# A change to a kernel

A Trainium2 kernel in raw Bass. Each change is traced through the code before it is run; then its result is given, and at the end why.

## The inputs

From the reference program:

~~~python
kernel_name = 'mk_hybrid_d1_jaxref_r8_591ad9'
~~~

The reference program's inputs, by name, type and shape:

~~~text
L0_attn_a_hidden_states: float32 [8, 512, 128]
L0_attn_a_ln_weight: float32 [128]
L0_attn_a_ln_bias: float32 [128]
L0_attn_a_k_weight: float32 [512, 128]
L0_attn_a_q_weight: float32 [512, 128]
L0_attn_a_bias: float32 [128]
L0_attn_b_w_qkv: float32 [384, 128]
L0_attn_b_w_out: float32 [128, 128]
L0_ffn_gate_w: float32 [128, 8]
L0_ffn_gate_b: float32 [8]
L0_ffn_w1: float32 [8, 128, 512]
L0_ffn_b1: float32 [8, 512]
L0_ffn_w2: float32 [8, 512, 128]
L0_ffn_b2: float32 [8, 128]
L0_ffn_ws1: float32 [128, 512]
L0_ffn_bs1: float32 [512]
L0_ffn_ws2: float32 [512, 128]
L0_ffn_bs2: float32 [128]
~~~

## The kernel

This version passes the check below. Parts that the changes do not touch are left out, as marked.

~~~python
from contextlib import ExitStack
import numpy as np
import concourse.bass as bass
from concourse import mybir
ALU = mybir.AluOpType
ACT = mybir.ActivationFunctionType
F32 = mybir.dt.float32
F16 = mybir.dt.float16
BF16 = mybir.dt.bfloat16
U32 = mybir.dt.uint32
I32 = mybir.dt.int32
AX = mybir.AxisListType
RMAX = bass.bass_isa.ReduceOp.max
P = 128
LN_EPS = 1e-5
HEADS, HEAD_DIM = 16, 8
E = 8
TPG = 4
GT = TPG * P
HB = 4
X_SCALE = 1024.0
# ... lines 22 to 32 left out
def wait(engine, semaphore, value):
    if isinstance(value, int) and value <= 0:
        return
    engine.wait_ge(semaphore, value)
def settle(engine, passed):
    engine.sem_inc(passed, 1)
def steps(engine, count, unroll, parts, table=None):
# ... lines 40 to 42 left out
    def straight(s):
        for lag, part in parts:
            u = s - lag
            if 0 <= u < count:
                part(u, u // unroll, u % unroll, *(table(u, 1) if table else ()))
# ... lines 48 to 53 left out
    with engine.Fori(0, loops) as i:
        known = {}
        for k in range(unroll):
            for lag, part in parts:
                c = (k - lag) % unroll
                h = i + (first + k - lag - c) // unroll
                if table and k - lag not in known:
                    known[k - lag] = table(i * unroll + (first + k - lag), 1)[0]
# ... lines 62 to 67 stand in the diff
    NG = B * S // GT
    NT = NG * TPG
# ... lines 70 to 75 left out
    HT = NT // 2
    PADS = E + SPARE
    NA = 2 * NG
    EARLY = 4
# ... lines 80 to 84 left out
    with ctx:
        def sb(name, shape, dt=F32):
            return ctx.enter_context(nc.sbuf_tensor(name, shape, dt))
        def sem(name):
            return ctx.enter_context(nc.semaphore(name))
        X = sb("X", [P, NT, D])
# ... lines 91 to 93 left out
        carved = [0]
        def carve(shape):
            n = int(np.prod(shape))
            ap = big[:, carved[0]:carved[0] + n]
            carved[0] += n
            names = "abcd"[:len(shape)]
            sizes = dict(zip(names, shape))
            return ap.rearrange(f"p ({' '.join(names)}) -> p {' '.join(names)}", **sizes)
        QT = sb("QT", [P, TOK])
        XT = QT[:].bitcast(F16).rearrange("p (g c t) -> p g c t", g=NG, c=2)
# ... lines 104 to 106 left out
        WQKV, WQKVT = sb("WQKV", [P, 3, D]), sb("WQKVT", [P, 3 * D])
        WO, WOT = sb("WO", [P, D]), sb("WOT", [P, D])
# ... lines 109 to 114 left out
        LNW, LNB = sb("LNW", [P, 1]), sb("LNB", [P, 1])
        ABIAS = sb("ABIAS", [P, D])
        ident, onesf = sb("ident", [P, P]), sb("onesf", [P, P])
        identh, identb = sb("identh", [P, P], F16), sb("identb", [P, P], BF16)
        onesb, before = sb("onesb", [P, P], BF16), sb("before", [P, P], BF16)
        mask = sb("mask", [P, D + HEADS])
# ... lines 121 to 131 left out
        peaks = sb("peaks", [P, 2, NG])
# ... lines 133 to 138 stand in the diff
        XN = quarters[:, 0:2 * GT].rearrange("p (r t d) -> p r t d", r=2, t=TPG)
        XTF = quarters[:, 2 * GT:4 * GT].rearrange("p (r t) -> p r t", r=2)
        YSQ = quarters[:, 4 * GT:6 * GT].rearrange("p (r t) -> p r t", r=2)
        RN = quarters[:, 6 * GT:8 * GT].rearrange("p (r t) -> p r t", r=2)
        SC, RR = sb("SC", [P, 4, 1024]), sb("RR", [P, 4, 1024])
        SS, RX = sb("SS", [P, 2, TPG]), sb("RX", [P, 2, TPG])
        junk = sb("junk", [P, TPG, D])
        XR = quarters.bitcast(F16).rearrange("p (t n) -> p t n", t=NT)
# ... lines 147 to 150 left out
        parts_at = carved[0]
        XNG = carve([2, TPG, D])
        carved[0] = parts_at
# ... lines 154 to 162 left out
        DD, TH = sb("DD", [P, NT]), sb("TH", [P, NT])
# ... lines 164 to 172 left out
        routing_at = carved[0]
# ... lines 174 to 179 stand in the diff
        TAIL = carve([RING * RS_TILES * (ROW - 2 * P) // 2]).bitcast(F16).rearrange("p (u r n) -> p u r n", u=RING,
# ... lines 181 to 183 left out
        HL3 = HLF.rearrange("p r n -> p (r n)")[:, 0:3 * HB * RU].rearrange("p (u n) -> p u n", u=3)
# ... lines 185 to 199 stand in the diff
        PC = [ctx.enter_context(nc.psum_tensor(f"PC{i}", [P, 512], F32)) for i in range(2)]
# ... lines 201 to 206 left out
        a_read = [sem(f"a_read{i}") for i in range(2)]
        b_read = [sem(f"b_read{i}") for i in range(2)]
        c_read = [sem(f"c_read{i}") for i in range(2)]
        per = NG // 2
        USES = [("setup", (0, 0), (1, 1), (1, 0)),
                ("query", (0, 0), (per, per), (per, per)),
                ("score", (NA // 2, NA // 2), (0, 0), (0, 0)),
# ... lines 214 to 225 stand in the diff
            g0 = NG // 2 * half
            return [(lag, lambda g, h, k, part=part: part(g0 + g, h, k, "ab"[half])) for lag, part in parts]
        def used(ring, part, slot):
            n = 0
            for name, *rings in USES:
                if name == part:
                    return n
                n += rings["ABC".index(ring)][slot]
            raise ValueError(part)
        def read(ring, part, slot, n):
            return used(ring, part, slot) + n + 1
        names = """x_first x_second kw_loaded small_loaded w1_loaded w2_loaded consts_made
# ... lines 238 to 250 left out
            rh_ready gelu_done rhh_ready rhl_ready ro_ready dst_ready out_done
# ... lines 252 to 258 stand in the diff
        CONSTS, SCALE_STEPS, TABLE_STEPS, SMALL = 31, 10, 14, 10
        def roots(norm):
            return norm + 2
        xt_turned = [s[f"xt_turned{i}"] for i in range(RING)]
        tail_loaded = [s[f"tail_loaded{i}"] for i in range(RING)]
        yg_loaded = [s[f"yg_loaded{i}"] for i in range(4)]
# ... lines 265 to 353 left out
        def _(pool):
# ... lines 355 to 399 left out
            def power(dst, src, n):
                return pool.tensor_tensor(out=dst, in0=src, in1=halfneg[:].to_broadcast([P, n]), op=ALU.pow)
# ... lines 402 to 419 left out
            def x_scale(n, h, k):
# ... lines 421 to 429 left out
                power(RX[:, slot, :], RX[:, slot, :], TPG).then_inc(s["rx_ready"], 1)
# ... lines 431 to 434 left out
            pool.iota(pad_rows[:, :, :, AT_DEST:AT_GATE].bitcast(I32),
# ... lines 436 to 453 stand in the diff
                    settle(pool, s["pool_passed"])
# ... lines 455 to 460 left out
        def _(act):
            def root(n):
                act.wait_ge(s["var_ready"], n)
                act.activation(EST[:], VA[:], ACT.Abs_reciprocal_sqrt).then_inc(s["root_ready"], 1)
# ... lines 465 to 527 left out
            for n in range(NA + 5):
                for lag, part in ((0, angle), (2, sixth), (0, angle_square), (5, value_squares)):
                    u = n - lag
# ... lines 531 to 560 stand in the diff
                    settle(act, s["act_passed"])
                    act.activation(XR[:, bass.ds(g * TPG, TPG), 0:D], XNG[:, k, :, :], ACT.Copy,
                                   scale=X_SCALE).then_inc(s["xh_ready"], 1)
                def turn(g, h, k, half):
                    n = layer * NG + g
                    act.wait_ge(s["xt_ready"], n + 1)
                    act.activation(XT[:, bass.ds(g, 1), :, :].rearrange("p a c t -> p (a c t)"),
                                   PBk[k][:].bitcast(F16), ACT.Copy).then_inc(b_read[k], 1)
                def shared_gelu(n, h, k, early=False):
                    if isinstance(n, int) and n < EARLY and not early:
                        return
                    m = layer * NA + n
                    act.wait_ge(s["h1_ready"], m + 1)
                    wait(act, s["hl_ready"], m - 3)
                    for b in range(2):
                        col = E * HB + 2 * (k % 2) + b
# ... lines 577 to 583 stand in the diff
                wait(act, s["xl_ready"], layer * NG)
# ... lines 585 to 597 stand in the diff
# ... lines 598 to 600 left out
                    act.activation(CT[:, slot, :, :].rearrange("p t c -> p (t c)"),
                                   PBk[slot][:].bitcast(BF16)[0:KB, 0:GT], ACT.Copy).then_inc(b_read[slot], 1)
# ... lines 603 to 618 left out
        def _(pe):
# ... lines 620 to 656 left out
            def value(n, h, k):
# ... lines 658 to 661 left out
                wait(pe, c_read[slot], used("C", "value", slot) + h)
# ... lines 663 to 666 left out
# ... lines 667 to 720 stand in the diff
                    wait(pe, b_read[k], used("B", gp, k) + h)
                    t16 = PBk[k][:].bitcast(F16)
# ... lines 723 to 728 left out
                    last.then_inc(s["xt_ready"], 1)
                def gate(g, h, k, half):
# ... lines 731 to 736 stand in the diff
                            last = pe.matmul(PC[k][:, t * E:(t + 1) * E], x, GS[:, w, :],
                                             start=(i == 0), stop=(i == 3))
                    last.then_inc(s["gate_ready"], 1)
                sp_ = f"shared{layer}"
# ... lines 741 to 753 left out
                if layer == 0:
# ... lines 755 to 769 stand in the diff
                    g, slot = 2 * h + k // 2, k // 2
                    pe.wait_ge(s["cb_parts"], (2 * layer + g // (NG // 2) + 1) * GATE_STEPS)
                    wait(pe, b_read[slot], used("B", sp_, slot) + h)
                    for t in range(TPG):
                        last = pe.transpose(PBk[slot][:].bitcast(BF16)[0:KB, t * P:(t + 1) * P],
                                            CB6[:, g * TPG + t, :], identb[:])
                    last.then_inc(s["cbt_ready"], 1)
# ... lines 777 to 829 left out
        def _(dve):
# ... lines 831 to 833 left out
            def bn(norm, g):
                for t in range(TPG):
                    last = dve.bn_stats(BN[:, bass.ds(g * TPG + t, 1), :].rearrange("p a n -> p (a n)"),
                                        tile_rows(g * TPG + t))
                last.then_inc(s["bn_done"], 1)
# ... lines 839 to 874 left out
            def normalise_to(rows, g):
                for t in range(TPG):
                    last = dve.tensor_scalar(rows[:, t, :], tile_rows(g * TPG + t),
                                             MEAN[:, bass.ds(g * TPG + t, 1)], RS[:, bass.ds(g * TPG + t, 1)],
                                             ALU.subtract, ALU.mult)
                last.then_inc(s["xn_done"], 1)
# ... lines 881 to 1007 left out
            def add_values(n, h, k):
# ... lines 1009 to 1017 left out
                last.then_inc(c_read[slot], 1)
                dve.wait_ge(c_read[slot], read("C", "value", slot, h))
                settle(dve, s["dve_passed"])
                bn(1, g)
            steps(dve, NA, 4, [(3, ninth), (0, third), (7, add_values)])
# ... lines 1023 to 1075 stand in the diff
                    settle(dve, s["dve_passed"])
                    normalise_to(XNG[:, k, :, :], g)
                def lo_part(g, h, k, half):
                    n = layer * NG + g
                    dve.wait_ge(s["xh_ready"], n + 1)
                    dve.scalar_tensor_tensor(XR[:, xg(g), D:2 * D], XNG[:, k, :, :], X_SCALE,
                                             XR[:, xg(g), 0:D], ALU.mult,
                                             ALU.subtract).then_inc(s["xl_ready"], 1)
                def logits(g, h, k, half):
                    n = layer * NG + g
                    dve.wait_ge(s["gate_ready"], n + 1)
                    dve.scalar_tensor_tensor(
                        LG[:, xg(g), :], PC[k][:, 0:TPG * E].rearrange("p (t e) -> p t e", t=TPG), INVG,
# ... lines 1089 to 1095 stand in the diff
                        n[0] += 1
                        several[-1].then_inc(s["route_step"], 1)
                        dve.wait_ge(s["route_step"], n[0])
# ... lines 1099 to 1105 stand in the diff
                    step(dve.tensor_tensor(OH[:, 0, :, :], lg, each(MX, 0), ALU.is_equal))
# ... lines 1107 to 1131 left out
                    dve.tensor_tensor(PADF[:], EX[:, :, HT - 1], tiles[:, :, HT - 1],
                                      ALU.add).then_inc(c_read[0], 1)
                    dve.wait_ge(s["places_ready"], done)
# ... lines 1135 to 1141 stand in the diff
                        ins = dve.tensor_reduce(SLF[:, mine, c], SLT[:, c, :, :], AX.X, ALU.add)
# ... lines 1143 to 1231 left out
                def later_table(n, h, k):
# ... lines 1233 to 1248 stand in the diff
                    dve.wait_ge(tail_loaded[k], 16 * (turns(layer, k) + h + 1))
# ... lines 1250 to 1262 left out
                def routed_out(u, h, k):
# ... lines 1264 to 1268 left out
                    dve.scalar_tensor_tensor(YT[:, k, :, :],
                                             down_out(k).rearrange("p (r d) -> p r d", r=RS_TILES), INV2,
# ... lines 1271 to 1294 stand in the diff
        "L0_ffn_ws2", "L0_ffn_bs2"]
def kernel(**inputs):
# ... lines 1297 to 1300 left out
    for name in _INS:
        a = np.ascontiguousarray(inputs[name])
        arrays[f"in_{name}"] = a
        args.append(nc.dram_tensor(f"in_{name}", a.shape, mybir.dt.from_np(a.dtype),
# ... lines 1305 to 1310 left out
~~~

## The check

Each version is built for the chip and then run in the instruction-level simulator with its race detector on. The run must end, and the outputs must be finite and agree with the reference within bounds. A version can fail by a data race, a semaphore race, a deadlock, NaN or inf, wrong values, a read of memory that it has not written, or a refusal by the build. The simulator fills memory that was never written with NaN and refuses most reads of bytes that still belong to an earlier tile.

## Change 1, to the kernel above

~~~diff
--- before.py
+++ after.py
@@ -62,6 +62,29 @@
                 part(h * unroll + c, h, c, *([known[k - lag]] if table else ()))
     for s in range(first + loops * unroll, count + most):
         straight(s)
+def straight(count, parts):
+    for n in range(count + max(lag for lag, _ in parts)):
+        for lag, part in parts:
+            if 0 <= n - lag < count:
+                part(n - lag)
+LIN_ORDER = ((1, "state"), (2, "project"), (3, "gate_turn"), (0, "turn_x"), (1, "out"), (0, "kv"), (0, "q"),
+             (3, "gate"), (1, "turn_out"))
+LIN_RING = {"kv": "A", "out": "A", "turn_out": "A", "turn_x": "B", "state": "B", "gate_turn": "B",
+            "q": "C", "project": "C", "gate": "C"}
+def lin_turns(groups):
+    used, turn = {}, {}
+    def take(what, g, ring, slot):
+        turn[what, g] = used.get((ring, slot), 0)
+        used[ring, slot] = turn[what, g] + 1
+    for n in range(groups + max(lag for lag, _ in LIN_ORDER)):
+        for lag, what in LIN_ORDER:
+            g = n - lag
+            if 0 <= g < groups:
+                if (what, g) == ("project", groups // 2 + 1):
+                    for slot in range(2):
+                        take("route", slot, "C", slot)
+                take(what, g, LIN_RING[what], g % 2)
+    return turn
 def build(nc, x_in, ln_w, ln_b, k_w, q_w, a_bias, w_qkv, w_out, gate_w, gate_b,
           w1, b1, w2, b2, ws1, bs1, ws2, bs2, out):
     B, S, D = x_in.shape
@@ -133,6 +156,7 @@
         kss, krs = sb("kss", [P, HB]), sb("krs", [P, HB])
         BN = sb("BN", [P, NT, 6])
         MEAN, VAR = sb("MEAN", [P, NT]), sb("VAR", [P, NT])
+        MV = sb("MV", [P, NT, 2])
         RS, VA, VB, EST = (sb(n, [P, NT]) for n in ("RS", "VA", "VB", "EST"))
         PB = sb("PB", [P, 2, HB, GT])
         quarters = PB[:].rearrange("p r b t -> p (r b t)")
@@ -174,6 +198,7 @@
         LG, MX = carve([NT, E]), carve([NT, 2])
         OH, CB2, EX, PLACE = carve([2, HT, E]), carve([2, HT, E]), carve([E, HT]), carve([HT, E])
         SLT = CB2
+        routing_end = carved[0]
         assert carved[0] <= NA * 1024, carved[0]
         carved[0] = routing_at
         XT2 = carve([RING * RU]).bitcast(F16).rearrange("p (u c t) -> p u c t", u=RING, c=2)
@@ -185,15 +210,18 @@
         DG = sb("DG", [P, RING, RS_TILES, 2], U32)
         YG = RR
         assert carved[0] <= NA * 1024, carved[0]
-        carved[0] = parts_at
-        QF, KF = carve([2, GT]), carve([2, TPG, D])
+        carved[0] = parts_at + 2 * TPG * D
         QP, KP = carve([2, GT]), carve([2, TPG, D])
-        QM, KM = YSQ, RN
+        QF, KF = QP, KP
         VF = carve([2, TPG, D + 1])
         KVM = carve([2, D + HEADS])
+        OT = carve([2, GT])
+        assert carved[0] <= routing_at, (carved[0], routing_at)
+        carved[0] = routing_end
         NRM, RNR = carve([2, TPG, HEADS]), carve([2, TPG, HEADS])
         OB2 = carve([2, TPG, D])
-        OT = carve([2, GT])
+        LXN = SC[:, 0, :].rearrange("p (r t d) -> p r t d", r=2, t=TPG)
+        LXT, QM, KM = (SC[:, i, :].rearrange("p (r t) -> p r t", r=2) for i in (1, 2, 3))
         assert carved[0] <= NA * 1024, carved[0]
         PA = [ctx.enter_context(nc.psum_tensor(f"PA{i}", [P, 1024], F32)) for i in range(2)]
         PBk = [ctx.enter_context(nc.psum_tensor(f"PB{i}", [P, 512], F32)) for i in range(2)]
@@ -214,12 +242,28 @@
                 ("value", (0, 0), (0, 0), (per, per))]
         for layer in range(2):
             if layer:
-                USES.append(("linear", (3 * per, 3 * per), (2 * per, 2 * per), (2 * per, 2 * per)))
-            for half in "ab":
-                USES += [(f"gate{layer}{half}", (0, 0), (per // 2,) * 2, (per // 2,) * 2),
-                         (f"route{layer}{half}", (0, 0), (0, 0), (1, 1))]
+                USES.append(("linear", (3 * per, 3 * per), (3 * per, 3 * per), (3 * per + 1, 3 * per + 1)))
+                USES.append((f"route{layer}b", (0, 0), (0, 0), (1, 1)))
+            else:
+                for half in "ab":
+                    USES += [(f"gate{layer}{half}", (0, 0), (per // 2,) * 2, (per // 2,) * 2),
+                             (f"route{layer}{half}", (0, 0), (0, 0), (1, 1))]
             USES += [(f"shared{layer}", (NA // 2, NA // 2), (per, per), (per, per)),
                      (f"routed{layer}", (0, 0), (0, 0), (0, 0))]
+        lin_turn = lin_turns(NG)
+        def route_free(layer, half, slot):
+            if (layer, half) == (1, 0):
+                return lin_free("route", slot)
+            return used("C", f"route{layer}{'ab'[half]}", slot)
+        norm_turn = {}
+        for n in range(NG + 2):
+            for lag, norm in ((0, 2), (2, 3)):
+                if 0 <= n - lag < NG:
+                    norm_turn[norm, n - lag] = len(norm_turn)
+        def lin_free(what, g):
+            return used(LIN_RING.get(what, "C"), "linear", g % 2) + lin_turn[what, g]
+        def lin_read(what, g):
+            return lin_free(what, g) + 1
         def turns(layer, k):
             return layer * (-(-(UNITS - k) // RING))
         def of_half(half, *parts):
@@ -252,7 +296,8 @@
             result_stored0 result_stored1 result_stored2 result_stored3 result_stored4 result_stored5
             yg_loaded0 yg_loaded1 yg_loaded2 yg_loaded3 x_moe1 x_moe
             l_xt l_q_ready l_kv_ready l_qe l_ke l_qf l_kf l_vf
-            l_state l_kvm l_out l_nrm l_rnr l_ot l_fin ones_made stored""".split()
+            l_state l_kvm l_out l_nrm l_rnr l_ot l_fin ones_made stored
+            aggr_done eps_added root_made shift_made l_xn g_xn""".split()
         s = {n: sem(n) for n in names}
         ROUTE_STEPS = 17
         GATE_STEPS = 5
@@ -436,18 +481,36 @@
                       pattern=[[RU, PADS], [P, RS_TILES], [0, 1]], base=2 * TOK,
                       channel_multiplier=1).then_inc(s["pads_made"], 1)
             for layer in range(2):
-                if layer:
-                    pool.wait_ge(s["x_moe"], 1)
-                    pool.memset(VF[:, :, :, D:D + 1], 1.0).then_inc(s["ones_made"], 1)
-                def scatter(g, h, slot):
+                def scatter(g, h, slot, tiles=range(TPG)):
                     pool.wait_ge(s["rows_ready"], layer * NG + g + 1)
                     settle(pool, s["pool_passed"])
-                    for t in range(TPG):
+                    for t in tiles:
                         for c in range(2):
                             pool.indirect_dma_start(
                                 routed, bass.IndirectOffsetOnAxis(ap=SLQ[:, slot, t, c:c + 1], axis=0),
                                 XHL[:, slot, t, c, :].bitcast(I32), None).then_inc(scattered[slot], 16)
-                steps(pool, NG, 4, [(0, scatter)])
+                if layer:
+                    pool.wait_ge(s["x_moe"], 1)
+                    pool.memset(VF[:, :, :, D:D + 1], 1.0).then_inc(s["ones_made"], 1)
+                    def group_root(g, norm):
+                        pool.wait_ge(s["eps_added"], norm_turn[norm, g] + 1)
+                        power(RS[:, g * TPG:(g + 1) * TPG], VA[:, g * TPG:(g + 1) * TPG],
+                              TPG).then_inc(s["root_made"], 1)
+                    for n in range(NG):
+                        group_root(n, 2)
+                        if 0 <= n - 2 < NG - 3:
+                            if n == NG - 1:
+                                scatter(0, 0, 0, range(2))
+                            group_root(n - 2, 3)
+                    scatter(0, 0, 0, range(2, TPG))
+                    group_root(NG - 2, 3)
+                    scatter(1, 0, 1, range(2))
+                    group_root(NG - 1, 3)
+                    scatter(1, 0, 1, range(2, TPG))
+                    for g in range(2, NG):
+                        scatter(g, g // 4, g % 4)
+                else:
+                    steps(pool, NG, 4, [(0, scatter)])
                 def store_results(u, h, k):
                     n = layer * UNITS + u
                     pool.wait_ge(s["out_done"], n + 1)
@@ -531,30 +594,6 @@
                     if 0 <= u < NA:
                         part(u, u // 4, u % 4)
             for layer in range(2):
-                if layer:
-                    root(roots(2))
-                    def lin_exp(g, h, k):
-                        act.wait_ge(s["l_kv_ready"], g + 1)
-                        wait(act, s["l_kf"], g - 1)
-                        kv = PA[k][:].rearrange("p (t c) -> p t c", t=TPG)
-                        act.activation(KM[:, k, :].rearrange("p (t d) -> p t d", t=TPG), kv[:, :, 0:D],
-                                       ACT.Exp).then_inc(s["l_ke"], 1)
-                        act.activation(KP[:, k, :, :], kv[:, :, 0:D], ACT.Relu).then_inc(s["l_ke"], 1)
-                        wait(act, s["l_state"], g - 1)
-                        act.activation(VF[:, k, :, 0:D], kv[:, :, D:2 * D], ACT.Copy).then_inc(a_read[k], 1)
-                        act.wait_ge(s["l_q_ready"], g + 1)
-                        wait(act, s["l_qf"], g - 1)
-                        act.activation(QM[:, k, :], PC[k][:], ACT.Exp).then_inc(s["l_qe"], 1)
-                        act.activation(QP[:, k, :], PC[k][:], ACT.Relu).then_inc(c_read[k], 1)
-                    def lin_turn_out(g, h, k):
-                        act.wait_ge(s["l_ot"], g + 1)
-                        wait(act, s["l_fin"], g - 1)
-                        act.activation(OT[:, k, :], PA[k][:, 0:GT], ACT.Copy).then_inc(a_read[k], 1)
-                    def lin_turn_x(g, h, k):
-                        act.wait_ge(s["l_xt"], g + 1)
-                        wait(act, s["l_q_ready"], g - 1)
-                        act.activation(XTF[:, k, :], PBk[k][:], ACT.Copy).then_inc(b_read[k], 1)
-                    steps(act, NG, 2, [(1, lin_exp), (0, lin_turn_x), (2, lin_turn_out)])
                 def hi_part(g, h, k, half):
                     n = layer * NG + g
                     act.wait_ge(s["xn_done"], NG * (1 + 2 * layer) + g + 1)
@@ -577,7 +616,63 @@
                         ins = act.activation(HF[:, k, b * GT:(b + 1) * GT], PA[k % 2][:, b * GT:(b + 1) * GT],
                                              ACT.Gelu, scale=INV1, bias=B1T[:, col:col + 1])
                     ins.then_inc(a_read[k % 2], 1)
-                root(roots(1 + 2 * layer))
+                def lin_exp_kv(g):
+                    k = g % 2
+                    act.wait_ge(s["l_kv_ready"], g + 1)
+                    wait(act, s["l_kf"], g - 1)
+                    wait(act, s["l_state"], g - 1)
+                    kv = PA[k][:].rearrange("p (t c) -> p t c", t=TPG)
+                    act.activation(KM[:, k, :].rearrange("p (t d) -> p t d", t=TPG), kv[:, :, 0:D], ACT.Exp)
+                    act.activation(KP[:, k, :, :], kv[:, :, 0:D], ACT.Relu).then_inc(s["l_ke"], 1)
+                    act.activation(VF[:, k, :, 0:D], kv[:, :, D:2 * D], ACT.Copy).then_inc(a_read[k], 1)
+                def lin_exp_q(g):
+                    k = g % 2
+                    act.wait_ge(s["l_q_ready"], g + 1)
+                    wait(act, s["l_qf"], g - 1)
+                    wait(act, s["l_out"], g - 1)
+                    act.activation(QM[:, k, :], PC[k][:], ACT.Exp)
+                    act.activation(QP[:, k, :], PC[k][:], ACT.Relu).then_inc(c_read[k], 1)
+                def lin_turn_out(g):
+                    k = g % 2
+                    act.wait_ge(s["l_ot"], g + 1)
+                    wait(act, s["l_fin"], g - 1)
+                    act.activation(OT[:, k, :], PA[k][:, 0:GT], ACT.Copy).then_inc(a_read[k], 1)
+                def shifted(rows, g):
+                    for t in range(g * TPG, (g + 1) * TPG):
+                        last = act.activation(rows[:, t - g * TPG, :], X[:, t, :], ACT.Identity,
+                                              scale=RS[:, t:t + 1], bias=VB[:, t:t + 1])
+                    return last
+                def lin_normalise(g):
+                    act.wait_ge(s["shift_made"], norm_turn[2, g] + 1)
+                    wait(act, s["l_xt"], g - 1)
+                    shifted(LXN[:, g % 2, :, :], g).then_inc(s["l_xn"], 1)
+                def lin_turn_x(g):
+                    k = g % 2
+                    act.wait_ge(s["l_xt"], g + 1)
+                    wait(act, s["l_q_ready"], g - 1)
+                    act.activation(LXT[:, k, :], PBk[k][:], ACT.Copy).then_inc(b_read[k], 1)
+                def gate_normalise(g):
+                    act.wait_ge(s["shift_made"], norm_turn[3, g] + 1)
+                    wait(act, s["xl_ready"], NG + g - 1)
+                    shifted(XNG[:, g % 2, :, :], g).then_inc(s["g_xn"], 1)
+                def gate_hi(g):
+                    act.wait_ge(s["g_xn"], g + 1)
+                    act.activation(XR[:, g * TPG:(g + 1) * TPG, 0:D], XNG[:, g % 2, :, :], ACT.Copy,
+                                   scale=X_SCALE).then_inc(s["xh_ready"], 1)
+                def gate_turn(g):
+                    k = g % 2
+                    act.wait_ge(s["xt_ready"], NG + g + 1)
+                    act.activation(XT[:, g, :, :].rearrange("p c t -> p (c t)"), PBk[k][:].bitcast(F16),
+                                   ACT.Copy).then_inc(b_read[k], 1)
+                def gap(half):
+                    act.wait_ge(s["gap_ready"], 2 * layer + half + 1)
+                    tiles = slice(half * HT, (half + 1) * HT)
+                    act.activation(TH[:, tiles], DD[:, tiles], ACT.Tanh, scale=0.5).then_inc(s["th_ready"], 1)
+                def first_gap(g):
+                    if g == NG - 1:
+                        gap(0)
+                if layer == 0:
+                    root(roots(1))
                 wait(act, s["hl_ready"], layer * NA)
                 wait(act, s["rhl_ready"], layer * UNITS)
                 wait(act, s["h1_ready"], layer * NA)
@@ -585,13 +680,20 @@
                 wait(act, s["rows_ready"], layer * NG)
                 if layer == 0:
                     act.wait_ge(s["o_ready"], NG)
-                for half in range(2):
-                    steps(act, NG // 2, 2, of_half(half, (0, hi_part), (1, turn)))
-                    act.wait_ge(s["gap_ready"], 2 * layer + half + 1)
-                    tiles = slice(half * HT, (half + 1) * HT)
-                    act.activation(TH[:, tiles], DD[:, tiles], ACT.Tanh, scale=0.5).then_inc(s["th_ready"], 1)
-                    for n in range(half * EARLY // 2, (half + 1) * EARLY // 2):
+                if layer:
+                    straight(NG, [(1, lin_exp_kv), (3, gate_normalise), (2, lin_turn_out), (3, gate_hi),
+                                  (1, lin_exp_q), (0, first_gap), (0, lin_normalise), (0, lin_turn_x),
+                                  (3, gate_turn)])
+                    for n in range(EARLY):
+                        if n == EARLY // 2:
+                            gap(1)
                         shared_gelu(n, 0, n, early=True)
+                else:
+                    for half in range(2):
+                        steps(act, NG // 2, 2, of_half(half, (0, hi_part), (1, turn)))
+                        gap(half)
+                        for n in range(half * EARLY // 2, (half + 1) * EARLY // 2):
+                            shared_gelu(n, 0, n, early=True)
                 def turn_gates(n, h, k):
                     if k % 2:
                         return
@@ -667,54 +769,73 @@
                 last.then_inc(s["o_ready"], 1)
             steps(pe, NA, 4, [(0, value)])
             for layer in range(2):
-                if layer:
-                    part = "linear"
-                    def lin_kv(g, h, k):
-                        pe.wait_ge(b_read[k], read("B", part, k, 2 * h))
-                        wait(pe, a_read[k], used("A", part, k) + 3 * h)
+                def lin_turn_x(g):
+                    k = g % 2
+                    pe.wait_ge(s["l_xn"], g + 1)
+                    wait(pe, b_read[k], lin_free("turn_x", g))
+                    for t in range(TPG):
+                        last = pe.transpose(PBk[k][:, t * P:(t + 1) * P], LXN[:, k, t, :], ident[:])
+                    last.then_inc(s["l_xt"], 1)
+                def lin_kv(g):
+                    k = g % 2
+                    pe.wait_ge(b_read[k], lin_read("turn_x", g))
+                    wait(pe, a_read[k], lin_free("kv", g))
+                    for t in range(TPG):
+                        last = pe.matmul(PA[k][:, t * 2 * D:(t + 1) * 2 * D], LXT[:, k, t * P:(t + 1) * P],
+                                         WQKVT[:, D:3 * D])
+                    last.then_inc(s["l_kv_ready"], 1)
+                def lin_q(g):
+                    k = g % 2
+                    wait(pe, c_read[k], lin_free("q", g))
+                    pe.matmul(PC[k][:], WQKVT[:, 0:D], LXT[:, k, :]).then_inc(s["l_q_ready"], 1)
+                def lin_state(g):
+                    k = g % 2
+                    pe.wait_ge(s["l_kf"], g + 1)
+                    pe.wait_ge(a_read[k], lin_read("kv", g))
+                    wait(pe, b_read[k], lin_free("state", g))
+                    for t in range(TPG):
+                        last = pe.matmul(PBk[k][:, 0:D + 1], KF[:, k, t, :], VF[:, k, t, :],
+                                         start=(t == 0), stop=(t == TPG - 1))
+                    last.then_inc(s["l_state"], 1)
+                def lin_out(g):
+                    k = g % 2
+                    pe.wait_ge(b_read[k], lin_read("state", g))
+                    pe.wait_ge(s["l_qf"], g + 1)
+                    wait(pe, a_read[k], lin_free("out", g))
+                    for t in range(TPG):
+                        last = pe.matmul(PA[k][:, t * 256:t * 256 + D + HEADS],
+                                         QF[:, k, t * P:(t + 1) * P], KVM[:, k, :])
+                    last.then_inc(s["l_out"], 1)
+                def lin_turn_out(g):
+                    k = g % 2
+                    pe.wait_ge(a_read[k], lin_read("out", g))
+                    for t in range(TPG):
+                        last = pe.transpose(PA[k][:, t * P:(t + 1) * P], OB2[:, k, t, :], ident[:])
+                    last.then_inc(s["l_ot"], 1)
+                def lin_project(g):
+                    k = g % 2
+                    if g == NG // 2 + 1:
+                        route(0)
+                    pe.wait_ge(a_read[k], lin_read("turn_out", g))
+                    wait(pe, c_read[k], lin_free("project", g))
+                    for t in range(TPG):
+                        last = pe.matmul(PC[k][:, t * D:(t + 1) * D], OT[:, k, t * P:(t + 1) * P], WOT[:])
+                    last.then_inc(s["l_fin"], 1)
+                def gate_rows_turn(g):
+                    k = g % 2
+                    pe.wait_ge(s["xl_ready"], NG + g + 1)
+                    wait(pe, b_read[k], lin_free("gate_turn", g))
+                    t16 = PBk[k][:].bitcast(F16)
+                    for c in range(2):
                         for t in range(TPG):
-                            last = pe.matmul(PA[k][:, t * 2 * D:(t + 1) * 2 * D],
-                                             XTF[:, k, t * P:(t + 1) * P], WQKVT[:, D:3 * D])
-                        last.then_inc(s["l_kv_ready"], 1)
-                    def lin_q(g, h, k):
-                        wait(pe, c_read[k], used("C", part, k) + 2 * h)
-                        pe.matmul(PC[k][:], WQKVT[:, 0:D], XTF[:, k, :]).then_inc(s["l_q_ready"], 1)
-                    def lin_state(g, h, k):
-                        pe.wait_ge(s["l_kf"], g + 1)
-                        pe.wait_ge(a_read[k], read("A", part, k, 3 * h))
-                        wait(pe, b_read[k], used("B", part, k) + 2 * h + 1)
-                        for t in range(TPG):
-                            last = pe.matmul(PBk[k][:, 0:D + 1], KF[:, k, t, :], VF[:, k, t, :],
-                                             start=(t == 0), stop=(t == TPG - 1))
-                        last.then_inc(s["l_state"], 1)
-                    def lin_out(g, h, k):
-                        pe.wait_ge(b_read[k], read("B", part, k, 2 * h + 1))
-                        pe.wait_ge(s["l_qf"], g + 1)
-                        wait(pe, a_read[k], used("A", part, k) + 3 * h + 1)
-                        for t in range(TPG):
-                            last = pe.matmul(PA[k][:, t * 256:t * 256 + D + HEADS],
-                                             QF[:, k, t * P:(t + 1) * P], KVM[:, k, :])
-                        last.then_inc(s["l_out"], 1)
-                    def lin_turn_out(g, h, k):
-                        pe.wait_ge(a_read[k], read("A", part, k, 3 * h + 1))
-                        for t in range(TPG):
-                            last = pe.transpose(PA[k][:, t * P:(t + 1) * P], OB2[:, k, t, :], ident[:])
-                        last.then_inc(s["l_ot"], 1)
-                    def lin_turn_x(g, h, k):
-                        pe.wait_ge(s["xn_done"], 2 * NG + g + 1)
-                        wait(pe, b_read[k], used("B", part, k) + 2 * h)
-                        for t in range(TPG):
-                            last = pe.transpose(PBk[k][:, t * P:(t + 1) * P], XN[:, k, t, :], ident[:])
-                        last.then_inc(s["l_xt"], 1)
-                    def lin_project(g, h, k):
-                        pe.wait_ge(a_read[k], read("A", part, k, 3 * h + 2))
-                        wait(pe, c_read[k], used("C", part, k) + 2 * h + 1)
-                        for t in range(TPG):
-                            last = pe.matmul(PC[k][:, t * D:(t + 1) * D], OT[:, k, t * P:(t + 1) * P], WOT[:])
-                        last.then_inc(s["l_fin"], 1)
-                    pe.wait_ge(s["ones_made"], 1)
-                    steps(pe, NG, 2, [(2, lin_state), (3, lin_project), (2, lin_out), (1, lin_kv),
-                                      (1, lin_q), (0, lin_turn_x), (2, lin_turn_out)])
+                            o = c * GT + t * P
+                            last = pe.transpose(t16[:, o:o + P], XR[:, g * TPG + t, c * D:(c + 1) * D], identh[:])
+                    last.then_inc(s["xt_ready"], 1)
+                def gate_logits(g):
+                    k = g % 2
+                    pe.wait_ge(b_read[k], lin_read("gate_turn", g))
+                    wait(pe, c_read[k], lin_free("gate", g))
+                    gate_products(g, k)
                 def turn(g, h, k, half):
                     gp, n = f"gate{layer}{half}", layer * NG + g
                     pe.wait_ge(s["xl_ready"], n + 1)
@@ -731,6 +852,8 @@
                     gp = f"gate{layer}{half}"
                     pe.wait_ge(b_read[k], read("B", gp, k, h))
                     wait(pe, c_read[k], used("C", gp, k) + h)
+                    gate_products(g, k)
+                def gate_products(g, k):
                     for t in range(TPG):
                         for i, (c, w) in enumerate(((0, 0), (0, 1), (1, 0), (1, 1))):
                             x = XT[:, bass.ds(g, 1), c, t * P:(t + 1) * P].rearrange("p a t -> p (a t)")
@@ -755,15 +878,27 @@
                     pe.wait_ge(s["gate_split"], 2)
                 pe.wait_ge(s["w_split"], CHUNKS)
                 pe.wait_ge(s["bias_scaled"], 1)
-                for half in range(2):
-                    steps(pe, NG // 2, 2, of_half(half, (1, turn), (2, gate)))
-                    for n in range(half * EARLY // 2, (half + 1) * EARLY // 2):
-                        shared_up(n, 0, n, early=True)
+                def route(half):
                     pe.wait_ge(s["pm_ready"], 2 * layer + half + 1)
                     pm = PM[:, half * HT:(half + 1) * HT, :].rearrange("p t e -> p (t e)")
                     for ring, weights, done in ((0, onesb, "counts_ready"), (1, before, "places_ready")):
-                        wait(pe, c_read[ring], used("C", f"route{layer}{'ab'[half]}", ring))
+                        wait(pe, c_read[ring], route_free(layer, half, ring))
                         pe.matmul(PC[ring][:, 0:HT * E], weights[:], pm).then_inc(s[done], 1)
+                if layer:
+                    pe.wait_ge(s["ones_made"], 1)
+                    lin_parts = {"turn_x": lin_turn_x, "kv": lin_kv, "q": lin_q, "state": lin_state, "out": lin_out,
+                                 "turn_out": lin_turn_out, "project": lin_project, "gate_turn": gate_rows_turn,
+                                 "gate": gate_logits}
+                    straight(NG, [(lag, lin_parts[what]) for lag, what in LIN_ORDER])
+                    for n in range(EARLY):
+                        shared_up(n, 0, n, early=True)
+                    route(1)
+                else:
+                    for half in range(2):
+                        steps(pe, NG // 2, 2, of_half(half, (1, turn), (2, gate)))
+                        for n in range(half * EARLY // 2, (half + 1) * EARLY // 2):
+                            shared_up(n, 0, n, early=True)
+                        route(half)
                 def gate_turn(n, h, k):
                     if k % 2:
                         return
@@ -1023,53 +1158,88 @@
             statistics(1)
             for layer in range(2):
                 sp_ = f"shared{layer}"
-                if layer:
-                    part = "linear"
-                    def lin_bn(g, h, k):
-                        dve.wait_ge(c_read[k], read("C", "linear", k, 2 * h + 1))
-                        settle(dve, s["dve_passed"])
-                        bn(3, g)
-                    def lin_normalise(g, h, k):
-                        wait(dve, s["l_xt"], g - 1)
-                        settle(dve, s["dve_passed"])
-                        normalise_to(XN[:, k, :, :], g)
-                    def lin_elu(g, h, k):
-                        dve.wait_ge(s["l_ke"], 2 * (g + 1))
-                        wait(dve, s["l_state"], g - 1)
-                        dve.scalar_tensor_tensor(KF[:, k, :, :].rearrange("p t d -> p (t d)"), KM[:, k, :],
-                                                 1.0, KP[:, k, :, :].rearrange("p t d -> p (t d)"), ALU.min,
-                                                 ALU.add).then_inc(s["l_kf"], 1)
-                        dve.wait_ge(c_read[k], read("C", "linear", k, 2 * h))
-                        wait(dve, s["l_out"], g - 1)
-                        dve.scalar_tensor_tensor(QF[:, k, :], QM[:, k, :], 1.0, QP[:, k, :], ALU.min,
-                                                 ALU.add).then_inc(s["l_qf"], 1)
-                    def lin_mask(g, h, k):
-                        dve.wait_ge(s["l_state"], g + 1)
-                        wait(dve, s["l_out"], g - 1)
-                        dve.tensor_tensor(KVM[:, k, 0:D], PBk[k][:, 0:D], mask[:, 0:D],
-                                          ALU.mult).then_inc(s["l_kvm"], 1)
-                        dve.tensor_scalar(KVM[:, k, D:D + HEADS], mask[:, D:D + HEADS],
-                                          PBk[k][:, D:D + 1], None, ALU.mult).then_inc(b_read[k], 1)
-                    def lin_divide(g, h, k):
-                        dve.wait_ge(s["l_out"], g + 1)
-                        o = PA[k][:].rearrange("p (t c) -> p t c", t=TPG)
-                        dve.tensor_scalar(NRM[:, k, :, :], o[:, :, D:D + HEADS], 1e-6, None,
-                                          ALU.max).then_inc(s["l_nrm"], 1)
-                        dve.wait_ge(s["l_nrm"], g + 1)
-                        dve.reciprocal(RNR[:, k, :, :], NRM[:, k, :, :]).then_inc(s["l_rnr"], 1)
-                        dve.wait_ge(s["l_rnr"], g + 1)
-                        wait(dve, s["l_ot"], g - 1)
-                        dve.tensor_tensor(OB2[:, k, :, :].rearrange("p t (n e) -> p t n e", n=HEADS),
-                                          o[:, :, 0:D].rearrange("p t (n e) -> p t n e", n=HEADS),
-                                          RNR[:, k, :, :].unsqueeze(3).to_broadcast([P, TPG, HEADS, HEAD_DIM]),
-                                          ALU.mult).then_inc(a_read[k], 1)
-                    def lin_add(g, h, k):
-                        dve.wait_ge(s["l_fin"], g + 1)
-                        dve.tensor_tensor(X[:, xg(g), :], PC[k][:].rearrange("p (t d) -> p t d", t=TPG),
-                                          X[:, xg(g), :], ALU.add).then_inc(c_read[k], 1)
-                    steps(dve, NG, 2, [(2, lin_mask), (3, lin_add), (0, lin_normalise),
-                                       (2, lin_divide), (3, lin_bn), (1, lin_elu)])
-                    statistics(3)
+                def combine(g, h, k, of=layer):
+                    n = of * NG + g
+                    dve.wait_ge(yg_loaded[k], 16 * (of * NG // 4 + h + 1))
+                    dve.wait_ge(c_read[k % 2], read("C", f"shared{of}", k % 2, 2 * h + k // 2))
+                    x = X[:, xg(g), :]
+                    y = YG[:, k, :].rearrange("p (t c d) -> p t c d", t=TPG, c=2)
+                    dve.tensor_tensor(x, y[:, :, 0, :], x, ALU.add).then_inc(s["x_moe1"], 1)
+                    dve.wait_ge(s["x_moe1"], n + 1)
+                    dve.tensor_tensor(x, y[:, :, 1, :], x, ALU.add).then_inc(s["x_moe"], 1)
+                def moments(g, norm):
+                    n, tiles = norm_turn[norm, g], slice(g * TPG, (g + 1) * TPG)
+                    bn(norm, g)
+                    dve.wait_ge(s["bn_done"], 2 * NG + n + 1)
+                    for t in range(g * TPG, (g + 1) * TPG):
+                        last = dve.bn_aggr(MV[:, t, :], BN[:, t, :])
+                    last.then_inc(s["aggr_done"], 1)
+                    dve.wait_ge(s["aggr_done"], n + 1)
+                    dve.tensor_scalar(VA[:, tiles], MV[:, tiles, 1], LN_EPS, None,
+                                      ALU.add).then_inc(s["eps_added"], 1)
+                def shift(g, norm):
+                    n, tiles = norm_turn[norm, g], slice(g * TPG, (g + 1) * TPG)
+                    dve.wait_ge(s["root_made"], n + 1)
+                    dve.scalar_tensor_tensor(VB[:, tiles], MV[:, tiles, 0], -1.0, RS[:, tiles], ALU.mult,
+                                             ALU.mult).then_inc(s["shift_made"], 1)
+                def lin_combine(g):
+                    combine(g, g // 4, g % 4, of=0)
+                    dve.wait_ge(s["x_moe"], g + 1)
+                    settle(dve, s["dve_passed"])
+                    moments(g, 2)
+                def lin_shift(g):
+                    shift(g, 2)
+                def lin_elu_k(g):
+                    k = g % 2
+                    dve.wait_ge(s["l_ke"], g + 1)
+                    dve.scalar_tensor_tensor(KF[:, k, :, :].rearrange("p t d -> p (t d)"), KM[:, k, :],
+                                             1.0, KP[:, k, :, :].rearrange("p t d -> p (t d)"), ALU.min,
+                                             ALU.add).then_inc(s["l_kf"], 1)
+                def lin_elu_q(g):
+                    k = g % 2
+                    dve.wait_ge(c_read[k], lin_read("q", g))
+                    dve.scalar_tensor_tensor(QF[:, k, :], QM[:, k, :], 1.0, QP[:, k, :], ALU.min,
+                                             ALU.add).then_inc(s["l_qf"], 1)
+                def lin_mask(g):
+                    k = g % 2
+                    dve.wait_ge(s["l_state"], g + 1)
+                    wait(dve, s["l_out"], g - 1)
+                    dve.tensor_tensor(KVM[:, k, 0:D], PBk[k][:, 0:D], mask[:, 0:D], ALU.mult)
+                    dve.tensor_scalar(KVM[:, k, D:D + HEADS], mask[:, D:D + HEADS],
+                                      PBk[k][:, D:D + 1], None, ALU.mult).then_inc(b_read[k], 1)
+                def lin_divide(g):
+                    k = g % 2
+                    dve.wait_ge(s["l_out"], g + 1)
+                    o = PA[k][:].rearrange("p (t c) -> p t c", t=TPG)
+                    dve.tensor_scalar(NRM[:, k, :, :], o[:, :, D:D + HEADS], 1e-6, None,
+                                      ALU.max).then_inc(s["l_nrm"], 1)
+                    dve.wait_ge(s["l_nrm"], g + 1)
+                    dve.reciprocal(RNR[:, k, :, :], NRM[:, k, :, :]).then_inc(s["l_rnr"], 1)
+                    dve.wait_ge(s["l_rnr"], g + 1)
+                    wait(dve, s["l_ot"], g - 1)
+                    dve.tensor_tensor(OB2[:, k, :, :].rearrange("p t (n e) -> p t n e", n=HEADS),
+                                      o[:, :, 0:D].rearrange("p t (n e) -> p t n e", n=HEADS),
+                                      RNR[:, k, :, :].unsqueeze(3).to_broadcast([P, TPG, HEADS, HEAD_DIM]),
+                                      ALU.mult).then_inc(a_read[k], 1)
+                def lin_add(g):
+                    k = g % 2
+                    dve.wait_ge(s["l_fin"], g + 1)
+                    dve.tensor_tensor(X[:, xg(g), :], PC[k][:].rearrange("p (t d) -> p t d", t=TPG),
+                                      X[:, xg(g), :], ALU.add).then_inc(c_read[k], 1)
+                    dve.wait_ge(c_read[k], lin_read("project", g))
+                    settle(dve, s["dve_passed"])
+                    moments(g, 3)
+                def gate_shift(g):
+                    shift(g, 3)
+                def gate_lo(g):
+                    lo_part(g, g // 2, g % 2, "")
+                def gate_logits(g):
+                    logits(g, g // 2, g % 2, "")
+                    if g == NG // 2 - 1:
+                        routing(0)
+                        rows(0)
+                    if NG // 2 <= g < NG - 1:
+                        rows(g - NG // 2 + 1)
                 def normalise(g, h, k, half):
                     n = layer * NG + g
                     wait(dve, s["xl_ready"], n - 1)
@@ -1089,7 +1259,7 @@
                         GB[:].unsqueeze(1).to_broadcast([P, TPG, E]), ALU.mult, ALU.add).then_inc(c_read[k], 1)
                 def routing(half):
                     letter = "ab"[half]
-                    rt, n = f"route{layer}{letter}", [(2 * layer + half) * ROUTE_STEPS]
+                    n = [(2 * layer + half) * ROUTE_STEPS]
                     first, done = half * HT, 2 * layer + half + 1
                     mine = slice(first, first + HT)
                     def step(*several):
@@ -1099,7 +1269,10 @@
                     def each(a, c):
                         return a[:, mine, c:c + 1].to_broadcast([P, HT, E])
                     for k in range(2):
-                        dve.wait_ge(c_read[k], read("C", f"gate{layer}{letter}", k, per // 2 - 1))
+                        if layer:
+                            dve.wait_ge(c_read[k], lin_read("gate", (half + 1) * NG // 2 - 2 + k))
+                        else:
+                            dve.wait_ge(c_read[k], read("C", f"gate{layer}{letter}", k, per // 2 - 1))
                     down = down_e[:].to_broadcast([P, HT, E])
                     lg = LG[:, mine, :]
                     step(dve.tensor_reduce(MX[:, mine, 0], lg, AX.X, ALU.max))
@@ -1135,7 +1308,7 @@
                     dve.tensor_tensor(PLACE, PC[1][:, 0:HT * E].rearrange("p (t e) -> p t e", t=HT),
                                       EX.rearrange("p e t -> p t e"), ALU.add).then_inc(c_read[1], 1)
                     for k in range(2):
-                        dve.wait_ge(c_read[k], read("C", rt, k, 0))
+                        dve.wait_ge(c_read[k], route_free(layer, half, k) + 1)
                     step(*[dve.tensor_tensor(SLT[:, c, :, :], PLACE, OH[:, c, :, :], ALU.mult)
                            for c in range(2)])
                     for c in range(2):
@@ -1233,16 +1406,22 @@
                     if isinstance(n, int) and n == 7:
                         table()
                 gates = ((0, normalise), (1, lo_part), (3, logits))
-                steps(dve, NG // 2, 2, of_half(0, *gates))
-                routing(0)
-                rows(0)
-                rows(1)
-                gate_parts(0)
-                steps(dve, NG // 2, 2, of_half(1, *gates))
-                rows(2)
-                rows(3)
+                if layer:
+                    straight(NG, [(0, lin_combine), (1, lin_elu_k), (4, gate_logits), (0, lin_shift), (3, gate_lo),
+                                  (1, lin_mask), (1, lin_elu_q), (2, lin_add), (1, lin_divide), (2, gate_shift)])
+                else:
+                    steps(dve, NG // 2, 2, of_half(0, *gates))
+                    routing(0)
+                    rows(0)
+                    rows(1)
+                    gate_parts(0)
+                    steps(dve, NG // 2, 2, of_half(1, *gates))
+                    rows(2)
+                    rows(3)
                 routing(1)
                 rows(4)
+                if layer:
+                    gate_parts(0)
                 wait(dve, s["rhl_ready"], layer * UNITS)
                 steps(dve, NA, 4, [(3, shared_add), (0, later_rows), (0, shared_split), (0, later_gates), (0, later_table)])
                 def routed_dest(u, h, k):
@@ -1271,24 +1450,8 @@
                                              DG[:, k, :, 1:2].bitcast(F32).to_broadcast([P, RS_TILES, D]),
                                              ALU.mult, ALU.mult).then_inc(s["out_done"], 1)
                 steps(dve, UNITS, RING, [(1, routed_dest), (1, routed_split), (3, routed_out)])
-                def combine(g, h, k):
-                    n = layer * NG + g
-                    dve.wait_ge(yg_loaded[k], 16 * (layer * NG // 4 + h + 1))
-                    dve.wait_ge(c_read[k % 2], read("C", sp_, k % 2, 2 * h + k // 2))
-                    x = X[:, xg(g), :]
-                    y = YG[:, k, :].rearrange("p (t c d) -> p t c d", t=TPG, c=2)
-                    dve.tensor_tensor(x, y[:, :, 0, :], x, ALU.add).then_inc(s["x_moe1"], 1)
-                    dve.wait_ge(s["x_moe1"], n + 1)
-                    dve.tensor_tensor(x, y[:, :, 1, :], x, ALU.add).then_inc(s["x_moe"], 1)
                 if layer:
                     steps(dve, NG, 4, [(0, combine)])
-                else:
-                    def bn_combined(g, h, k):
-                        dve.wait_ge(s["x_moe"], g + 1)
-                        settle(dve, s["dve_passed"])
-                        bn(2, g)
-                    steps(dve, NG, 4, [(0, combine), (1, bn_combined)])
-                    statistics(2)
 _INS = ["L0_attn_a_hidden_states", "L0_attn_a_ln_weight", "L0_attn_a_ln_bias", "L0_attn_a_k_weight",
         "L0_attn_a_q_weight", "L0_attn_a_bias", "L0_attn_b_w_qkv", "L0_attn_b_w_out", "L0_ffn_gate_w",
         "L0_ffn_gate_b", "L0_ffn_w1", "L0_ffn_b1", "L0_ffn_w2", "L0_ffn_b2", "L0_ffn_ws1", "L0_ffn_bs1",
~~~

### Trace

1. The hunks, in order.
- A module-level `straight`, `LIN_ORDER`, `LIN_RING` and `lin_turns` simulate the PE order and number each use of PA/PB/PC.
- `MV` is a new [P, NT, 2] tensor.
- `routing_end` is new, and the linear buffers are re-carved: QF=QP, KF=KP, OT below `routing_at`, NRM/RNR/OB2 after `routing_end`, and LXN/LXT/QM/KM in SC.
- USES is merged for layer 1; `route_free`, `norm_turn`, `lin_free`, `lin_read` and six semaphores are new.
- Pool gets `group_root` and split scatters.
- ACT, PE and DVE layer 1 become straight software pipelines that merge the previous combine, linear attention and gating.

2. Sizes. `rows(0)` to `rows(4)` with `later_rows` fit NG=8, so per=4, NT=32, HT=16, NA=16. MV adds 256 bytes per partition. The new carve is XNG 1024, QP 1024, KP 1024, VF 1032, KVM 288, OT 1024, which makes 5416 words from `parts_at` and is asserted below `routing_at`. That value is on left-out lines.

3. Do the USES totals match? Per slot, A takes kv, out and turn_out: 3·4=12=`3 * per`. B takes turn_x, state and gate_turn: 12. C takes q, project and gate, plus one route: 13=`3 * per + 1`. `route1b` adds one on C afterwards. The counts agree.

4. PE trip n=6 by hand: state5, project4, gate_turn3, turn_x6, out5, kv6, q6, gate3, turn_out5. project4 (C slot 0) follows gate2, read by DVE `gate_logits(2)` at DVE n=6, whose `gate_ready` came at PE n=5. q6 (slot 0) follows project4, read by `lin_add(4)` at DVE n=6. gate_turn3 (B slot 1) follows state5, read by `lin_mask(5)`, which needs state5. turn_x6 (B slot 0) follows gate_turn2, read by ACT at n=5. out5 (A slot 1) follows kv5, read by `lin_exp_kv(5)`. kv6 (slot 0) follows turn_out4, read by ACT `lin_turn_out(4)`. No cycle appears.

5. ACT trip n=6: exp_kv5 needs kv5 from PE n=5; gate_normalise3 needs `gate_shift(3)` from DVE n=5; lin_turn_out4 needs PE turn_out4 from n=5; exp_q5 needs q5; lin_normalise6 needs `lin_shift(6)`, which DVE issues after elu_k5 and gate_logits2. Both can proceed. `gate_lo(3)` needs gate_hi3, ahead of lin_normalise6 on ACT. Each blocking edge points to something earlier.

6. Does the routing at n=7 deadlock? DVE `gate_logits(3)` calls `routing(0)`, waiting for counts from PE `route(0)`, placed in project(5) at PE n=7. Before it PE runs state6, needing `lin_elu_k(6)` (DVE, before gate_logits3) and the VF copy of exp_kv6 (ACT, before `first_gap`). Route slot 0 waits for q6's read, by exp_q6, listed before `first_gap`. Slot 1 waits for gate3's read, made by `logits` before `routing`. ACT `gap(0)` then waits only for DVE. `take("route", ...)` precedes ("project", 5) in the numbering, as on PE. It closes.

7. Pool order against `norm_turn`: n=7 gives (2,7), then (3,5), (3,6), (3,7). Pool does root(7,2), scatter half of group 0, root(5,3), the other half, root(6,3), half of group 1, root(7,3). The scatter of group 0 waits for `rows(0)`, issued by DVE at n=7 before `gate_shift(5)` needs root(5,3). `rows(1)` comes in gate_logits(4) at n=8, before gate_shift(7) at n=9. Each `root_made` threshold meets its own increment, and each group's scatter still totals eight DMAs of 16.

8. Could a layer 0 YG load sit on pool and block `group_root(0, 2)`? A load for group 5 would wait for the combine of group 1, which comes after `lin_shift(0)`. The issuing lines are left out; `yg_loaded` rises 16 per group and the results already go out through pool's `store_results`, whereas pool's indirect scatters take eight DMAs a group. Nothing printed places these loads on pool.

9. In-place aliases. KF=KP: ACT overwrites KP for g after `wait(act, s["l_state"], g - 1)`, so PE has finished KF of g-2; DVE reads and writes the same elements. QF=QP: the `l_out` wait at g-1 does the same. QM is covered by `l_qf`, KM by `l_kf`. `l_ke` now rises only on the Relu; the Trainium skill states that ScalarE's queue is strict FIFO, and the increment sits on the later ACT instruction, so the Exp before it is covered.

10. LXN, LXT, XNG, OT and OB2. LXN slot g%2 waits `l_xt` g-1, so transpose g-2 is done. LXT waits `l_q_ready` g-1, with kv issued before q. XNG waits `xl_ready` NG+g-1. OT waits `l_fin` g-1, OB2 waits `l_ot` g-1. XN and XTF used to lie in `quarters`, which XR also covers; the move to SC is what keeps gate_hi's XR writes off them. The layer 0 contents of SC and the carve are dead once combine(0) runs on DVE, since that follows all of layer 0's routed steps.

11. RS, VA, VB, MV. First writers: `bn_aggr` writes MV, `aggr_done` is waited, VA follows, pool writes RS, DVE waits `root_made`, writes VB, and ACT waits `shift_made`. Norm 3 for g rewrites VA after `lin_add(g)` waited `l_fin` g+1, which stands behind l_xn(g), so ACT's read of RS and VB for norm 2 is over. The same-engine bn to bn_aggr hazard has `bn_done` at 2·NG+n+1; the two earlier norms gave 2·NG. The skill's warning on same-engine read-after-write is met by these waits. X for bn in `lin_add` waits `lin_read("project", g)`.

12. Operands. Identity takes [P,1] scale and bias; pool's pow touches SBUF only; lin_mask reads PSUM in at most one tensor input per instruction. All are legal.

13. The tail. ACT runs gelu 0 and 1, `gap(1)`, then gelu 2 and 3; PE issues shared_up 0 to 3, then `route(1)`. shared_up 2 and 3 need only gelu 0 and 1. DVE `routing(1)` waits `lin_read("gate", 6+k)`. If HF lies on SC, `h1_ready` follows PE's last out and its `l_qf` wait, so QM and KM are free.

14. Two placements rest on left-out lines: whether XHL, now written by `rows(0)` while linear groups 6 and 7 run, shares words with QP to OT; and whether `gate_parts(0)` reads half-sized scratch that `routing(1)` overwrites. Layer 0 writes XNG while group 0 and 1 scatters may still read XHL, which speaks against XHL overlying at least the start of that region. `rows(1)` to `rows(3)` stay before `routing(1)`, as in layer 0.

15. Weighing. No printed line gives a cycle, a miscounted turn or an unordered access. The riskiest access is PE's route write into PC[0] amid the linear groups, closed by `wait(pe, c_read[ring], route_free(layer, half, ring))` with exp_q placed before `first_gap`. The forecast is a pass, with a race in the re-carved region as the main residual risk.

Verdict before the run: it passes the check (chance of passing: 70 in 100).

### Result

The version deadlocked.

~~~text
DeadlockException: Deadlock detected!
simulate(): machine quiescent with 9 timeline(s) still parked — deadlock:
  Core 0: PL waits for DVE, DVE waits for PL.
  The program has branches, so an instruction said to be still to come may never run.
  Core 0: PL is stuck at I-1827 (TensorTensor, kernel.py:446): eps_added (Sem228) is 14 and must be >= 15. DVE I-12723 (TensorScalarPtr, kernel.py:1178) would add 1, but comes 23 instructions after I-12690, where DVE is stuck; 1 more instruction would add to it.
  Core 0: DVE is stuck at I-12690 (TensorScalarPtr, kernel.py:1183): root_made (Sem229) is 13 and must be >= 14. PL I-1827 (TensorTensor, kernel.py:446) would add 1, but PL is stuck at it; 1 more instruction would add to it.
  Core 0: SP is stuck at I-638 (EventSemaphore, just before kernel.py:363): table_ready (Sem176) is 1 and must be >= 2. DVE I-12949 (TensorCopy, kernel.py:1397) would add 1, but comes 161 instructions after I-12690, where DVE is stuck.
  Core 0: PE is stuck at I-7957 (EventSemaphore, just before kernel.py:797): l_kf (Sem216) is 7 and must be >= 8. DVE I-12692 (TensorScalarPtr, kernel.py:1195) would add 1, but comes 1 instruction after I-12690, where DVE is stuck.
  Core 0: ACT is stuck at I-3373 (EventSemaphore, just before kernel.py:642): shift_made (Sem230) is 13 and must be >= 14. DVE I-12690 (TensorScalarPtr, kernel.
~~~

## Trying a fix

With NG=8, `norm_turn` gives (3,5) turn 13, (3,6) turn 14 and (3,7) turn 15. DVE is stuck in `shift` at `root_made` 13 of 14: `gate_shift(5)`. Pool is stuck in `group_root` at `eps_added` 14 of 15, which is `group_root(6, 3)`, while DVE's add stands behind its wait. Pool made eight norm 2 roots and only five norm 3 roots: `if 0 <= n - 2 < NG - 3`, added by the change, admits n=2 to 6, so group 5 has no root. The same bound makes `if n == NG - 1` unreachable, so tiles 0 and 1 of group 0 are never scattered. SP, PE and ACT wait on DVE. The bound must admit n=7; mending it restores both missing pieces in `norm_turn` order, as a separate call after the loop would not without repeating both.

~~~diff
--- before.py
+++ after.py
@@ -499,5 +499,5 @@
                     for n in range(NG):
                         group_root(n, 2)
-                        if 0 <= n - 2 < NG - 3:
+                        if 0 <= n - 2 < NG - 2:
                             if n == NG - 1:
                                 scatter(0, 0, 0, range(2))
~~~

Pool now makes 16 roots in turn order, and group 0 gets all eight scatter DMAs. The first half waits for `rows(0)`, which DVE issues in trip 7 before `gate_shift(5)`, so no new cycle arises. The space totals stay. The tail was never reached: `gate_parts(0)` after `routing(1)`, and scatters beside the re-carved buffers, rest on left-out lines and could still hide a race or wrong values. That residual risk is moderate, and a pass is more likely. Chance of passing: 80 in 100.

The patched version passed the check.

The run confirms the bound as the cause and the new order as free of deadlock; the patched version was not run on a chip. The patch cures the fault: it issues the missing root and half scatter and gives up nothing of the change. Placing both calls between the loop and its tail would also do. The forecast's worry about `gate_parts(0)` and the re-carved buffers was a guess at left-out lines; the check found no fault there. Its "The tail was never reached" is too wide: pool was stuck at `group_root(6, 3)`, which comes after `scatter(0, 0, 0, range(2, TPG))`, so the first run had entered pool's tail. It had not reached the rest of that tail or `routing(1)` and `gate_parts(0)` on DVE.

## Why change 1 failed

The rule comes from the code: each `root_made` threshold counts one `group_root` per entry of `norm_turn`, so the pool has to issue every entry once, in that order. Before the change, `steps(pool, NG, 4, [(0, scatter)])` covered every group's scatter, and layer 1 had no per-group roots to count.

A chip would hang too: the debugging page of the Trainium skill names unsatisfiable semaphore waits as a cause of hangs. No chip run shows it.

The trace in hindsight. Step 7 went wrong. It wrote "Pool does root(7,2), scatter half of group 0, root(5,3), the other half", taking the order that `norm_turn` requires and the nested `n == NG - 1` as evidence that the trip happens. The guard `0 <= n - 2 < NG - 3` was never evaluated at n = 7. Its closing claims, that each `root_made` threshold meets its increment and that each group's scatter totals eight DMAs, fail with it. The `group_root` calls after the loop cover only groups 6 and 7, which shows the hole at 5. The patched version gives the order that the step described.

Step 15's "No printed line gives a cycle, a miscounted turn" is therefore false.

To carry over. Where a loop with a range guard is peeled into a tail, evaluate the guard at the last trip with real numbers, and check that loop and tail together issue every index once. A nested condition that the outer guard makes unreachable can reveal the missing trip.
